# A change to a kernel

A Trainium2 kernel in raw Bass. Each change is traced through the code before it is run; then its result is given, and at the end why.

## The inputs

The reference program's inputs, by name, type and shape:

~~~text
x: float32 [32, 256, 512]
adj: float32 [32, 256, 256]
L0_gnn_router_w: float32 [512, 4]
L0_gnn_router_b: float32 [4]
L0_gnn_expert_w: float32 [4, 512, 512]
L0_gnn_bn_gamma: float32 [4, 512]
L0_gnn_bn_beta: float32 [4, 512]
L1_gnn_Wq: float32 [512, 512]
L1_gnn_Wk: float32 [512, 512]
L1_gnn_Wv: float32 [512, 512]
L1_gnn_Wo: float32 [512, 512]
~~~

## The kernel

This version passes the check below. Parts that the changes do not touch are left out, as marked.

~~~python
from contextlib import ExitStack
import concourse.bass as bass
from concourse import mybir
F32 = mybir.dt.float32
F32R = mybir.dt.float32r
BF16 = mybir.dt.bfloat16
F16 = mybir.dt.float16
U32 = mybir.dt.uint32
ALU = mybir.AluOpType
ACT = mybir.ActivationFunctionType
AX_X = mybir.AxisListType.X
P = 128
B = 32
N = 256
D = 512
E = 4
H = 16
HD = D // H
NT = N // P
KT = D // P
HPT = P // HD
PAIRS = B // 2
SCALE = float(D) ** -0.5
LN_EPS = 1e-5
BN_EPS = 1e-5
BIG = 3.0e38
HALF = KT // 2
VW = 3 * HD + 2
LEAD = 4
FIRST = 4
HILO = ((0, 0), (0, 1), (1, 0))
def build(nc, x, adj, adj_t, router_w, router_b, expert_w, gamma, beta, attn_w, out):
    with ExitStack() as ctx:
        def sem(name):
            return ctx.enter_context(nc.semaphore(name))
        scratch = nc.dram_tensor("out_t_scratch", (B, P, KT * N), F32, kind="Internal").ap()
        x_rows = x.rearrange("b (t p) d -> b p t d", p=P)
        out_rows = out.rearrange("b (t p) d -> b p t d", p=P)
        adj_rows = adj.rearrange("b (t p) m -> b p t m", p=P)
        adj_t_rows = adj_t.rearrange("b (t p) n -> b p t n", p=P)
        expert_rows = expert_w.rearrange("e (k p) d -> e p k d", p=P)
        attn_rows = attn_w.rearrange("w (k p) d -> (w k) p d", p=P)
        def sb(name, shape, dt=F32, stack=ctx):
            return stack.enter_context(nc.sbuf_tensor(name, shape, dt))
        attn_hi = sb("attn_hi", [P, 4 * KT, D], F32R)
        with nc.sbuf_tensor("raw_w", [P, E * KT, D], F32) as raw_w:
            pass
        attn_lo = sb("attn_lo", [P, 4 * KT, D], F32R)
        ident = sb("ident", [P, P])
        ident16 = sb("ident16", [P, P], F16)
        neg_half = sb("neg_half", [P, 2])
        out_moments = sb("out_moments", [P, B, KT, 6])
        top1_row = sb("top1_row", [1, B])
        bn_apply = sb("bn_apply", [P, 2, B, KT])
        def ps(name, shape, dt=F32, stack=ctx):
            return stack.enter_context(nc.psum_tensor(name, shape, dt))
        ident_zero = sem("ident_zero")
        ident_ready = sem("ident_ready")
        small_landed = sem("small_landed")
        raw_w_landed = [sem(f"raw_w_landed{e}") for e in range(E)]
        expert_hi_ready = sem("expert_hi_ready")
        expert_lo_ready = sem("expert_lo_ready")
        pads_ready = sem("pads_ready")
        x_landed = [sem(f"x_landed{u}") for u in range(2)]
        adj_t_landed = [sem(f"adj_t_landed{u}") for u in range(2)]
        attn_raw_landed = sem("attn_raw_landed")
        attn_hi_ready = sem("attn_hi_ready")
        attn_lo_ready = sem("attn_lo_ready")
        partials_ready = sem("partials_ready")
        moments_ready = sem("moments_ready")
        pool_step = sem("pool_step")
        ln_ready = sem("ln_ready")
        h_ready = sem("h_ready")
        ht_in_psum = sem("ht_in_psum")
        ht_hi_ready = sem("ht_hi_ready")
        ht_lo_ready = sem("ht_lo_ready")
        logits_in_psum = sem("logits_in_psum")
        logits_ready = sem("logits_ready")
        best_ready = sem("best_ready")
        index_ready = sem("index_ready")
        support_in_psum = sem("support_in_psum")
        support_hi_ready = sem("support_hi_ready")
        support_lo_ready = sem("support_lo_ready")
        adj_hi_ready = sem("adj_hi_ready")
        adj_ready = sem("adj_ready")
        out_in_psum = sem("out_in_psum")
        out_t_ready = sem("out_t_ready")
        out_moments_ready = sem("out_moments_ready")
        out_t_stored = [sem(f"out_t_stored{u}") for u in range(2)]
        top1_ready = sem("top1_ready")
        top1_spread = sem("top1_spread")
        bn_step = sem("bn_step")
        bn_var_ready = sem("bn_var_ready")
        bn_inv_step = sem("bn_inv_step")
        bn_ready = sem("bn_ready")
        def wait_past(eng, which, value):
            if not isinstance(value, int) or value > 0:
                eng.wait_ge(which, value)
        waits_passed = sem("waits_passed")
        def wait_alone(eng, which, value):
            eng.wait_ge(which, value)
            eng.sem_inc(waits_passed, 1)
        with ExitStack() as one:
# ... lines 104 to 121 left out
            best = sb("best", [1, 8], F32, one)
            index = sb("index", [1, 2, 8], U32, one)
            support_hl = sb("support_hl", [P, 2, NT, D], F32R, one)
            out_t = sb("out_t", [P, 2, KT, N], F32, one)
            ones_row = sb("ones_row", [1, P], F32, one)
            x_flat = x_in[:].rearrange("p u t d -> p (u t d)")
            taken = [0]
            def tmp(*shape):
                size = 1
                for s in shape:
                    size *= s
                taken[0] += size
                names = " ".join("abcd"[:len(shape)])
                return x_flat[:, taken[0] - size:taken[0]].rearrange(f"p ({names}) -> p {names}", **dict(zip("abcd", shape)))
# ... lines 136 to 148 left out
            ps_ht = ps("ps_ht", [P, KT, N], F32, one)
            ps_support = ps("ps_support", [P, NT, D], F32, one)
            ps_out = ps("ps_out", [P, KT, N], F32, one)
            ps_small = ps("ps_small", [P, 512], F32, one)
            block = one.enter_context(nc.Block())
            @block.sync
            def _(sp):
                def load_x(i, u):
                    sp.dma_start(x_in[:, u], x_rows[2 * i + u]).then_inc(x_landed[u], 16)
                def load_adj(i, u):
                    sp.dma_start(adj_t_in[:, u], adj_t_rows[2 * i + u]).then_inc(adj_t_landed[u], 16)
# ... lines 160 to 173 left out
                def pair(i, last):
                    wait_past(sp, attn_lo_ready, i)
                    sp.dma_start(attn_raw[:], attn_rows[i]).then_inc(attn_raw_landed, 16)
                    for u in range(2):
                        b = 2 * i + u
                        if not last:
                            sp.wait_ge(adj_ready, b + 1)
                            load_adj(i + 1, u)
                        if not last and u == 0:
                            sp.wait_ge(h_ready, b + 2)
                            load_x(i + 1, 1)
                        if u == 1 and (not isinstance(i, int) or i < PAIRS - 2):
                            sp.wait_ge(h_ready, b + 2)
                            load_x(i + 2, 0)
                        sp.wait_ge(out_t_ready, b + 1)
                        sp.dma_start(scratch[b], out_t[:, u].rearrange("p k n -> p (k n)")).then_inc(out_t_stored[u], 16)
# ... lines 190 to 197 left out
            def _(pool):
# ... lines 199 to 207 left out
                def normaliser(i, u):
                    b = 2 * i + u
                    wait_past(pool, ln_ready, b)
                    wait_alone(pool, moments_ready, b + 1)
                    pool.tensor_scalar(ln_tmp[:, 0], moments[:, u, :, 1], LN_EPS, 1.0, ALU.add, ALU.mult)
                    pool.tensor_scalar(ln_tmp[:, 1], moments[:, u, :, 0], -1.0, 1.0, ALU.mult, ALU.mult).then_inc(pool_step, 1)
                    pool.wait_ge(pool_step, 2 * b + 1)
                    pool.tensor_tensor(ln_scale[:, u], ln_tmp[:, 0], neg_half[:], ALU.pow).then_inc(pool_step, 1)
                    pool.wait_ge(pool_step, 2 * b + 2)
                    pool.tensor_tensor(ln_shift[:, u], ln_tmp[:, 1], ln_scale[:, u], ALU.mult).then_inc(ln_ready, 1)
                def split_adj(i, u):
                    b = 2 * i + u
                    wait_alone(pool, adj_t_landed[u], 16 * (i + 1))
                    pool.tensor_copy(adj_t_hl[:, u, 0], adj_t_in[:, u]).then_inc(adj_hi_ready, 1)
                    pool.wait_ge(adj_hi_ready, b + 1)
                    pool.tensor_tensor(adj_t_hl[:, u, 1], adj_t_in[:, u], adj_t_hl[:, u, 0].bitcast(F32),
                                       ALU.subtract).then_inc(adj_ready, 1)
                def split_attn(i):
                    wait_alone(pool, attn_raw_landed, 16 * (i + 1))
                    pool.tensor_copy(attn_hi[:, i], attn_raw[:]).then_inc(attn_hi_ready, 1)
                    pool.wait_ge(attn_hi_ready, i + 1)
                    pool.tensor_tensor(attn_lo[:, i], attn_raw[:], attn_hi[:, i].bitcast(F32),
                                       ALU.subtract).then_inc(attn_lo_ready, 1)
                normaliser(0, 0)
                normaliser(0, 1)
                split_adj(0, 0)
                split_adj(0, 1)
                def pair(i, last):
                    for u in range(2):
                        b = 2 * i + u
                        if not last:
                            normaliser(i + 1, u)
                        if u == 0:
                            split_attn(i)
                        if not last:
                            wait_alone(pool, out_in_psum, b + 1)
                            split_adj(i + 1, u)
                pair(0, False)
                with pool.Fori(1, PAIRS - 1) as i:
                    pair(i, False)
                pair(PAIRS - 1, True)
                pool.wait_ge(bn_var_ready, 1)
                pool.tensor_tensor(einv, evar, bn_half[:], ALU.pow).then_inc(bn_inv_step, 1)
            @block.scalar
            def _(act):
                def split_expert(e):
                    act.wait_ge(raw_w_landed[e], 16)
                    for k in range(KT * e, KT * (e + 1)):
                        act.activation(expert_hi[:, k], raw_w[:, k], ACT.Copy).then_inc(expert_hi_ready, 1)
                def normalise(i, u):
                    act.wait_ge(ln_ready, 2 * i + u + 1)
                    for t in range(NT):
                        op = act.activation(h[:, u, t], x_in[:, u, t], ACT.Relu, bias=ln_shift[:, u, t:t + 1],
                                            scale=ln_scale[:, u, t:t + 1])
                    op.then_inc(h_ready, 1)
                def ht_high(i, u):
                    act.wait_ge(ht_in_psum, 2 * i + u + 1)
                    for k in range(KT):
                        act.activation(ht_hl[:, u, 0, k], ps_ht[:, k], ACT.Copy,
                                       accum_out=h_sum[:, u, k:k + 1]).then_inc(ht_hi_ready, 1)
                normalise(0, 0)
                split_expert(0)
                ht_high(0, 0)
                normalise(0, 1)
                for e in range(1, E):
                    split_expert(e)
                def pair(i, last):
                    for u in range(2):
                        b = 2 * i + u
                        ni, nu = (i, 1) if u == 0 else (i + 1, 0)
                        more = u == 0 or not last
                        wait_past(act, out_in_psum, b)
                        for t in range(NT):
                            act.wait_ge(support_in_psum, NT * b + t + 1)
                            act.activation(support_hl[:, 0, t], ps_support[:, t], ACT.Copy).then_inc(support_hi_ready, 1)
                        if more:
                            ht_high(ni, nu)
                        if not last:
                            normalise(i + 1, u)
                        act.wait_ge(out_in_psum, b + 1)
                        wait_past(act, out_t_stored[u], 16 * i)
                        act.activation(out_t[:, u], ps_out[:], ACT.Copy).then_inc(out_t_ready, 1)
                pair(0, False)
                with act.Fori(1, PAIRS - 1) as i:
                    pair(i, False)
                pair(PAIRS - 1, True)
            @block.vector
            def _(dve):
                def row_moments(i, u):
                    wait_past(dve, moments_ready, 2 * i + u)
                    dve.wait_ge(x_landed[u], 16 * (i + 1))
                    for t in range(NT):
                        op = dve.bn_stats(partials[:, t], x_in[:, u, t])
                    op.then_inc(partials_ready, 1)
                    wait_alone(dve, partials_ready, 2 * i + u + 1)
                    for t in range(NT):
                        op = dve.bn_aggr(moments[:, u, t], partials[:, t])
                    op.then_inc(moments_ready, 1)
                def ht_low(i, u):
                    for k in range(0, KT, HALF):
                        dve.wait_ge(ht_hi_ready, KT * (2 * i + u) + k + HALF)
                        dve.tensor_tensor(ht_hl[:, u, 1, k:k + HALF], ps_ht[:, k:k + HALF],
                                          ht_hl[:, u, 0, k:k + HALF].bitcast(F32), ALU.subtract).then_inc(ht_lo_ready, 1)
                def choose(i, u):
                    b = 2 * i + u
                    wait_past(dve, index_ready, b)
                    dve.wait_ge(logits_in_psum, b + 1)
                    dve.scalar_tensor_tensor(out=logits[0:1, 0:E], in0=ps_small[0:1, 0:E], scalar=1.0 / N,
                                             in1=router_bias[:], op0=ALU.mult, op1=ALU.add).then_inc(logits_ready, 1)
                    wait_alone(dve, logits_ready, b + 1)
                    dve.max(best[:], logits[:]).then_inc(best_ready, 1)
                    wait_alone(dve, best_ready, b + 1)
                    dve.max_index(index[:, u], best[:], logits[:]).then_inc(index_ready, 1)
                    dve.wait_ge(index_ready, b + 1)
                    dve.tensor_copy(top1_row[0:1, bass.ds(b, 1)], index[:, u, 0:1]).then_inc(top1_ready, 1)
                step = [0]
                def then(op):
                    step[0] += 1
                    op.then_inc(bn_step, 1)
                    dve.wait_ge(bn_step, step[0])
                def count_graphs():
                    dve.wait_ge(top1_spread, 1)
                    then(dve.tensor_copy(top1_all, ps_small[:, 0:B]))
                    for e in range(E):
                        op = dve.tensor_scalar(onehot[:, e], top1_all, float(e), None, ALU.is_equal)
                    then(op)
                    then(dve.tensor_reduce(ecount, onehot, AX_X, ALU.add))
                    then(dve.tensor_scalar(ecount, ecount, float(N), 1.0, ALU.mult, ALU.max))
                    then(dve.reciprocal(ecount, ecount))
                dve.memset(logits[:], -BIG)
                dve.memset(ones_row[:], 1.0).then_inc(pads_ready, 1)
                dve.wait_ge(pads_ready, 1)
                dve.wait_ge(small_landed, 64)
                row_moments(0, 0)
                row_moments(0, 1)
                ht_low(0, 0)
                for k in range(KT * E):
                    dve.wait_ge(expert_hi_ready, k + 1)
                    dve.tensor_tensor(expert_lo[:, k], raw_w[:, k], expert_hi[:, k].bitcast(F32),
                                      ALU.subtract).then_inc(expert_lo_ready, 1)
                choose(0, 0)
                def pair(i, last):
                    for u in range(2):
                        b = 2 * i + u
                        ni, nu = (i, 1) if u == 0 else (i + 1, 0)
                        more = u == 0 or not last
                        for t in range(NT):
                            dve.wait_ge(support_hi_ready, NT * b + t + 1)
                            dve.tensor_tensor(support_hl[:, 1, t], ps_support[:, t], support_hl[:, 0, t].bitcast(F32),
                                              ALU.subtract).then_inc(support_lo_ready, 1)
                            if t == 0 and not last:
                                row_moments(i + 1, u)
                        if more:
                            ht_low(ni, nu)
                            choose(ni, nu)
                        else:
                            count_graphs()
                        dve.wait_ge(out_t_ready, b + 1)
                        for k in range(KT):
                            op = dve.bn_stats(out_moments[:, b, k], out_t[:, u, k])
                        op.then_inc(out_moments_ready, 1)
                pair(0, False)
                with dve.Fori(1, PAIRS - 1) as i:
                    pair(i, False)
                pair(PAIRS - 1, True)
                dve.wait_ge(out_moments_ready, B)
                m = out_moments[:].rearrange("p b k s -> p s k b")
                half = float(N // 2)
                dve.tensor_tensor(gtmp[:, 0], m[:, 1], m[:, 1], ALU.mult)
                dve.tensor_tensor(gtmp[:, 1], m[:, 4], m[:, 4], ALU.mult)
                then(dve.tensor_tensor(gsum[:, 0], m[:, 1], m[:, 4], ALU.add))
                then(dve.tensor_tensor(gtmp[:, 0], gtmp[:, 0], gtmp[:, 1], ALU.add))
                then(dve.tensor_tensor(gsum[:, 1], m[:, 2], m[:, 5], ALU.add))
                dve.tensor_scalar(gsum[:, 0], gsum[:, 0], half, None, ALU.mult)
                then(dve.scalar_tensor_tensor(out=gsum[:, 1], in0=gtmp[:, 0], scalar=half, in1=gsum[:, 1],
                                              op0=ALU.mult, op1=ALU.add))
                mask = onehot.unsqueeze(2).to_broadcast([P, E, KT, B])
                for s in range(2):
                    then(dve.tensor_tensor(pick, gsum[:, s].unsqueeze(1).to_broadcast([P, E, KT, B]), mask, ALU.mult))
                    then(dve.tensor_reduce(esum[:, s], pick, AX_X, ALU.add))
                for s in range(2):
                    then(dve.tensor_tensor(emean[:, s], esum[:, s], ecount.unsqueeze(2).to_broadcast([P, E, KT]), ALU.mult))
                then(dve.tensor_tensor(etmp, emean[:, 0], emean[:, 0], ALU.mult))
                then(dve.tensor_tensor(evar, emean[:, 1], etmp, ALU.subtract))
                dve.tensor_scalar(evar, evar, BN_EPS, None, ALU.add).then_inc(bn_var_ready, 1)
                dve.wait_ge(bn_inv_step, 1)
                then(dve.tensor_tensor(eab[:, 0], einv, bn_gb[:, 0], ALU.mult))
                then(dve.tensor_tensor(etmp, emean[:, 0], eab[:, 0], ALU.mult))
                then(dve.tensor_tensor(eab[:, 1], bn_gb[:, 1], etmp, ALU.subtract))
                for s in range(2):
                    pv = pick.rearrange("p e k b -> p (e k b)").rearrange("p (b k e) -> p b k e", b=B, k=KT)
                    then(dve.tensor_tensor(pv, onehot.rearrange("p e b -> p b e").unsqueeze(2).to_broadcast([P, B, KT, E]),
                                           eab[:, s].rearrange("p e k -> p k e").unsqueeze(1).to_broadcast([P, B, KT, E]), ALU.mult))
                    then(dve.tensor_reduce(bn_apply[:, s], pv, AX_X, ALU.add))
            @block.tensor
            def _(pe):
                chosen = pe.alloc_register("chosen_expert")
                def transpose_h(i, u):
                    b = 2 * i + u
                    pe.wait_ge(h_ready, b + 1)
                    wait_past(pe, ht_lo_ready, KT // HALF * b)
                    for k in range(KT):
                        for t in range(NT):
                            op = pe.transpose(ps_ht[:, k, t * P:(t + 1) * P], h[:, u, t, k * P:(k + 1) * P], ident[:])
                    op.then_inc(ht_in_psum, 1)
                def route(i, u):
                    b = 2 * i + u
                    pe.wait_ge(ht_hi_ready, KT * (b + 1))
                    wait_past(pe, index_ready, b)
                    for k in range(KT):
                        op = pe.matmul(ps_small[0:1, 0:E], h_sum[:, u, k:k + 1], router[:, k], start=(k == 0), stop=(k == KT - 1))
                    op.then_inc(logits_in_psum, 1)
                def support(i, u, t, w):
                    b = 2 * i + u
                    wait_past(pe, support_lo_ready, NT * b)
                    for n, (s, m) in enumerate(HILO):
                        if (s, m) == (1, 0):
                            pe.wait_ge(ht_lo_ready, KT // HALF * (b + 1))
                        for k in range(KT):
                            weights = (expert_hi, expert_lo)[m]
                            op = pe.matmul(ps_support[:, t], ht_hl[:, u, s, k, t * P:(t + 1) * P],
                                           weights[:, bass.ds(w + k, 1), :].rearrange("p o d -> p (o d)"),
                                           start=(n == 0 and k == 0), stop=(n == 2 and k == KT - 1))
                    op.then_inc(support_in_psum, 1)
                def aggregate(i, u, tiles):
                    b = 2 * i + u
                    if tiles[0] == 0:
                        pe.wait_ge(adj_ready, b + 1)
                        wait_past(pe, out_t_ready, b)
                    for t in range(NT):
                        if tiles[0] == 0:
                            pe.wait_ge(support_lo_ready, NT * b + t + 1)
                        for k in tiles:
                            for n, (s, m) in enumerate(HILO):
                                op = pe.matmul(ps_out[:, k], support_hl[:, s, t, k * P:(k + 1) * P], adj_t_hl[:, u, m, t],
                                               start=(n == 0 and t == 0), stop=(n == 2 and t == NT - 1))
                    if tiles[0] == 1:
                        op.then_inc(out_in_psum, 1)
                pe.wait_ge(ident_ready, 1)
                transpose_h(0, 0)
                pe.wait_ge(small_landed, 64)
                route(0, 0)
                pe.wait_ge(expert_lo_ready, KT * E)
                def pair(i, last):
                    for u in range(2):
                        b = 2 * i + u
                        ni, nu = (i, 1) if u == 0 else (i + 1, 0)
                        more = u == 0 or not last
                        wait_alone(pe, index_ready, b + 1)
                        pe.reg_load(chosen, index[0:1, u, 0:1])
                        w = pe.snap(chosen, min_val=0, max_val=E - 1) * KT
                        support(i, u, 0, w)
                        support(i, u, 1, w)
                        if more:
                            transpose_h(ni, nu)
                        if not more:
                            pe.wait_ge(top1_ready, B)
                            pe.matmul(ps_small[:, 0:B], ones_row[:], top1_row[:], start=True, stop=True).then_inc(top1_spread, 1)
                        aggregate(i, u, (0, HALF))
                        if more:
                            route(ni, nu)
                        aggregate(i, u, (1, HALF + 1))
                pair(0, False)
                with pe.Fori(1, PAIRS - 1) as i:
                    pair(i, False)
                pair(PAIRS - 1, True)
        phase_two(nc, ctx, wait_alone, wait_past, x_rows, adj_rows, scratch, out_rows, attn_hi, attn_lo, ident, ident16, neg_half, bn_apply)
EARLY, MID, LATE = 0.0, 0.25, 0.5
AT_Y = 4 + MID
AT_QK3 = (5 + MID, 6 + MID)
AT_NORM = (5 + LATE, 5 + LATE)
AT_H = (7 + MID, 7 + LATE)
AT_QK = {0: (8 + LATE, 9 + LATE), 1: (13 + LATE, 14 + MID), 2: (15 + MID, 16 + MID)}
AT_V = {0: (10 + MID, 11 + MID), 1: (12 + MID, 12 + MID)}
AT_O = (13 + EARLY, 17 + EARLY)
OUT = {"qk3": (6 + EARLY, 6 + MID), "h0": (7 + EARLY, 7 + MID), "h1": (7 + MID, 7 + LATE),
       "qk0": (9 + EARLY, 9 + MID), "v0": (11 + EARLY, 11 + MID), "v1": (12 + EARLY, 12 + MID), "o0": (13 + EARLY, 13 + EARLY),
       "qk1": (14 + EARLY, 14 + MID), "qk2": (16 + EARLY, 16 + MID), "o1": (17 + EARLY, 17 + EARLY)}
GATHER_LATER = (5,)
AT_PROJECT = {0: (17 + LATE, 18 + MID), 1: (18 + MID, 19 + MID)}
AT_BIAS = 17
AT_APPLY = 18
QK_BANK = (1, 1, 0, 0)
H_BANK = (1, 0)
def phase_two(nc, ctx, wait_alone, wait_past, x_rows, adj_rows, scratch, out_rows, attn_hi, attn_lo, ident, ident16,
              neg_half, bn_apply):
    def sem(name):
        return ctx.enter_context(nc.semaphore(name))
    def sb(name, shape, dt=F32):
        return ctx.enter_context(nc.sbuf_tensor(name, shape, dt))
    def ps(name, shape, dt=F32):
        return ctx.enter_context(nc.psum_tensor(name, shape, dt))
    x_in = sb("x2_in", [P, 2, NT, D])
    y = sb("y", [P, 2, KT, N])
    adj_in = sb("adj_in", [P, NT, N])
    bias = sb("bias", [P, 2, NT, N])
    scale_shift = sb("scale_shift", [P, 2, KT])
    x1 = sb("x1", [P, 2, NT, D])
    partials = sb("partials2", [P, NT, 6])
    moments = sb("moments2", [P, NT, 2])
    ln_tmp = sb("ln_tmp2", [P, 2, NT])
    ln_scale = sb("ln_scale2", [P, NT])
    ln_shift = sb("ln_shift2", [P, NT])
    h2 = sb("h2", [P, NT, D])
    h2t = sb("h2t", [P, 2, KT, N], F32R)
    q = sb("q", [P, 2, 2, KT, N], F32R)
    k_ = sb("k", [P, 2, 2, KT, N], F32R)
    v = sb("v", [P, 2, NT, H, VW], BF16)
    v_rest = sb("v_rest", [P, NT, D])
    a = sb("a", [P, 2, NT, N])
    least = sb("least", [P, 4, NT])
    nonzero = sb("nonzero", [P, 2, NT, H])
    prob = sb("prob", [P, 4, NT, N])
    prob16 = sb("prob16", [P, 4, 2, NT, N], F16)
    pt = sb("pt", [P, 2, 2, NT, N], F16)
    o_raw = sb("o_raw", [P, NT, 2, HD])
    row_sum = sb("row_sum", [P, NT, 2])
    row_scale = sb("row_scale", [P, NT, 2])
    o = sb("o", [P, NT, H, HD])
    ot = sb("ot", [P, 2, KT, N], F32R)
    result = sb("result", [P, 2, NT, D])
    ps_g = ps("ps_g", [P, 2, 512])
    ps_s = ps("ps_s", [P, 2, NT, N])
# ... lines 531 to 574 left out
    def head_at(i, u, h, last):
        if h < 0 or (h >= H and last):
            return None
        if h < H:
            return i, u, h
        return (i, 1, h - H) if u == 0 else (i + 1, 0, h - H)
    def nxt(i, u):
        return (i, 1) if u == 0 else (i + 1, 0)
    def run(eng, slot):
        def pair(i, last):
            for u in range(2):
                for s in range(FIRST, FIRST + H):
                    slot(i, u, s, last and u == 1, last)
        for s in range(-LEAD, FIRST):
            slot(0, 0, s, False, False)
        pair(0, False)
        with eng.Fori(1, PAIRS - 1) as i:
            pair(i, False)
        pair(PAIRS - 1, True)
    block = ctx.enter_context(nc.Block())
    @block.sync
    def _(sp):
        def load(i, u):
            b = 2 * i + u
            sp.dma_start(y[:, u].rearrange("p k n -> p (k n)"), scratch[b]).then_inc(landed[u], 16)
            sp.dma_start(x_in[:, u], x_rows[b]).then_inc(landed[u], 16)
        def load_adj(i, u):
            sp.dma_start(adj_in[:], adj_rows[2 * i + u]).then_inc(adj_landed, 16)
# ... lines 603 to 607 left out
        def pair(i, last):
            for u in range(2):
                b = 2 * i + u
                if not last:
                    sp.wait_ge(x1_ready, NT * (b + 1))
                    load(i + 1, u)
                    sp.wait_ge(bias_ready, b + 2)
                    load_adj(i + 1, u)
                for t in range(NT):
                    sp.wait_ge(result_ready, NT * b + t + 1)
                    sp.dma_start(out_rows[b][:, t], result[:, u, t]).then_inc(stored[u], 16)
# ... lines 619 to 625 left out
    def _(pool):
        def double_adj(i, u):
            b = 2 * i + u
            pool.wait_ge(adj_landed, 16 * (b + 1))
            pool.tensor_tensor(bias[:, u], adj_in[:], adj_in[:], ALU.add).then_inc(bias_ready, 1)
        def apply_bn(i, u):
            b = 2 * i + u
            wait_past(pool, y_ready, b)
            pool.tensor_copy(scale_shift[:], bn_apply[:, :, bass.ds(b, 1)].rearrange("p s o k -> p s (o k)")
                             ).then_inc(scale_shift_ready, 1)
            wait_alone(pool, scale_shift_ready, b + 1)
            wait_alone(pool, landed[u], 32 * (i + 1))
            for k in range(KT):
                op = pool.tensor_scalar(y[:, u, k], y[:, u, k], scale_shift[:, 0, k:k + 1], scale_shift[:, 1, k:k + 1],
                                        ALU.mult, ALU.add)
            op.then_inc(y_ready, 1)
        def normaliser(i, u):
            b = 2 * i + u
            for t in range(NT):
                wait_past(pool, h2_ready[t], b)
            wait_alone(pool, moments_ready, b + 1)
            pool.tensor_scalar(ln_tmp[:, 0], moments[:, :, 1], LN_EPS, 1.0, ALU.add, ALU.mult)
            pool.tensor_scalar(ln_tmp[:, 1], moments[:, :, 0], -1.0, 1.0, ALU.mult, ALU.mult).then_inc(pool_step, 1)
            pool.wait_ge(pool_step, 2 * b + 1)
            pool.tensor_tensor(ln_scale[:], ln_tmp[:, 0], neg_half[:], ALU.pow).then_inc(pool_step, 1)
            pool.wait_ge(pool_step, 2 * b + 2)
            pool.tensor_tensor(ln_shift[:], ln_tmp[:, 1], ln_scale[:], ALU.mult).then_inc(ln_ready, 1)
        def split_v(i, u, t):
            n = NT * (2 * i + u) + t + 1
            rest = v_rest[:, t].rearrange("p (h d) -> p h d", h=H)
            wait_alone(pool, v_rest_ready, n)
            pool.tensor_copy(v[:, u, t, :, HD:2 * HD], rest).then_inc(v2_ready, 1)
            pool.wait_ge(v2_ready, n)
            pool.tensor_tensor(v[:, u, t, :, 2 * HD:3 * HD], rest, v[:, u, t, :, HD:2 * HD],
                               ALU.subtract).then_inc(v3_ready, 1)
        def split_prob(i, u, h):
            g = H * (2 * i + u) + h
            wait_past(pool, pt_in_psum, g - 3)
            wait_alone(pool, exp_ready, g + 1)
            pool.tensor_scalar(prob16[:, h % 4, 0], prob[:, h % 4], 1.0, 1.0, ALU.mult, ALU.mult).then_inc(p_hi_ready, 1)
            pool.wait_ge(p_hi_ready, g + 1)
            pool.tensor_tensor(prob16[:, h % 4, 1], prob[:, h % 4], prob16[:, h % 4, 0], ALU.subtract).then_inc(p_lo_ready, 1)
        double_adj(0, 0)
        apply_bn(0, 0)
# ... lines 670 to 678 left out
        def slot(i, u, s, last, last_pair):
            ni, nu = nxt(i, u)
            if s == AT_Y - MID + 1 and not last:
                normaliser(ni, nu)
            if not last:
                for t in range(NT):
                    if s == AT_V[t][1] - MID + 1:
                        split_v(ni, nu, t)
            if s == AT_BIAS and not last_pair:
                pool.wait_ge(biased_ready, H * (2 * i + u + 1))
                double_adj(i + 1, u)
            if s == AT_APPLY and not last_pair:
                apply_bn(i + 1, u)
            if head := head_at(i, u, s + LEAD, last):
# ... lines 693 to 695 left out
    def _(act):
        def normalise(i, u):
            b = 2 * i + u
            wait_past(act, h2t_in_psum, 2 * b)
            act.wait_ge(ln_ready, b + 1)
            act.activation(h2[:, 0], x1[:, u, 0], ACT.Relu, bias=ln_shift[:, 0:1], scale=ln_scale[:, 0:1]
                           ).then_inc(h2_ready[0], 1)
        def h2t_high(i, u, half):
            act.wait_ge(h2t_in_psum, 2 * (2 * i + u) + half + 1)
            act.activation(h2t[:, 0, 2 * half:2 * half + 2], ps_g[:, H_BANK[half]], ACT.Relu).then_inc(h2t_hi_ready, 1)
        def qk_high(i, u, t):
            act.wait_ge(qk_in_psum, KT * (2 * i + u) + t + 1)
            act.activation(q[:, u, 0, t], ps_g[:, QK_BANK[t], 0:N], ACT.Copy, scale=SCALE)
            act.activation(k_[:, u, 0, t], ps_g[:, QK_BANK[t], N:2 * N], ACT.Copy).then_inc(qk_hi_ready, 1)
        def v_high(i, u, t):
            act.wait_ge(v_in_psum, NT * (2 * i + u) + t + 1)
            act.activation(v[:, u, t, :, 0:HD], ps_g[:, t].rearrange("p (h d) -> p h d", h=H), ACT.Copy).then_inc(v1_ready, 1)
        def ot_high(i, u, half):
            b = 2 * i + u
            wait_past(act, projected, NT * b)
            act.wait_ge(ot_in_psum, 2 * b + half + 1)
            act.activation(ot[:, 0, 2 * half:2 * half + 2], ps_g[:, half], ACT.Copy).then_inc(ot_hi_ready, 1)
        def softmax_exp(i, u, h):
            g = H * (2 * i + u) + h
            wait_past(act, p_lo_ready, g - 3)
            act.wait_ge(biased_ready, g + 1)
            for t in range(NT):
                op = act.activation(prob[:, h % 4, t], a[:, h % 2, t], ACT.Exp, bias=least[:, h % 4, t:t + 1], scale=-1.0)
            op.then_inc(exp_ready, 1)
        def pt_out(i, u, h):
            g = H * (2 * i + u) + h
            wait_past(act, pv_in_psum, g - 1)
            act.wait_ge(pt_in_psum, g + 1)
            act.activation(pt[:, h % 2], ps_pt[:, h % 2], ACT.Copy).then_inc(pt_ready, 1)
        normalise(0, 0)
        for half in range(2):
# ... lines 732 to 737 left out
        def pieces(i, u, at, last):
            ni, nu = nxt(i, u)
            if at == AT_NORM[0] and not last:
                normalise(ni, nu)
            for half in range(2):
                if at == OUT[f"o{half}"][0]:
# ... lines 744 to 748 left out
            for half in range(2):
                if at == OUT[f"h{half}"][0]:
                    h2t_high(ni, nu, half)
            for t in AT_QK:
                if at == OUT[f"qk{t}"][0]:
                    qk_high(ni, nu, t)
            for t in AT_V:
                if at == OUT[f"v{t}"][0]:
                    v_high(ni, nu, t)
        def slot(i, u, s, last, last_pair):
            pieces(i, u, s + EARLY, last)
            if head := head_at(i, u, s + LEAD, last):
                softmax_exp(*head)
            pieces(i, u, s + MID, last)
            if head := head_at(i, u, s + 2, last):
                pt_out(*head)
            pieces(i, u, s + LATE, last)
        run(act, slot)
    @block.vector
    def _(dve):
        def residual_one(i, u):
            b = 2 * i + u
            dve.wait_ge(landed[u], 32 * (i + 1))
            for t in range(NT):
                dve.wait_ge(y_in_psum, NT * b + t + 1)
                dve.scalar_tensor_tensor(out=x1[:, u, t], in0=ps_g[:, t], scalar=0.0, in1=x_in[:, u, t],
                                         op0=ALU.max, op1=ALU.add).then_inc(x1_ready, 1)
        def row_moments(i, u):
            b = 2 * i + u
            wait_past(dve, moments_ready, b)
            wait_past(dve, ln_ready, b)
            dve.wait_ge(x1_ready, NT * (b + 1))
            for t in range(NT):
                op = dve.bn_stats(partials[:, t], x1[:, u, t])
            op.then_inc(partials_ready, 1)
            wait_alone(dve, partials_ready, b + 1)
            for t in range(NT):
                op = dve.bn_aggr(moments[:, t], partials[:, t])
            op.then_inc(moments_ready, 1)
        def normalise(i, u):
            b = 2 * i + u
            wait_past(dve, h2t_in_psum, 2 * b)
            dve.wait_ge(ln_ready, b + 1)
            dve.tensor_scalar(h2[:, 1], x1[:, u, 1], ln_scale[:, 1:2], ln_shift[:, 1:2], ALU.mult, ALU.add
                              ).then_inc(h2_ready[1], 1)
        def h2t_low(i, u, half):
            dve.wait_ge(h2t_hi_ready, 2 * (2 * i + u) + half + 1)
            dve.scalar_tensor_tensor(out=h2t[:, 1, 2 * half:2 * half + 2].rearrange("p k n -> p (k n)"),
                                     in0=ps_g[:, H_BANK[half]], scalar=0.0,
                                     in1=h2t[:, 0, 2 * half:2 * half + 2].rearrange("p k n -> p (k n)").bitcast(F32),
                                     op0=ALU.max, op1=ALU.subtract).then_inc(h2t_lo_ready, 1)
        def qk_low(i, u, t):
            dve.wait_ge(qk_hi_ready, KT * (2 * i + u) + t + 1)
            dve.scalar_tensor_tensor(out=q[:, u, 1, t], in0=ps_g[:, QK_BANK[t], 0:N], scalar=SCALE,
                                     in1=q[:, u, 0, t].bitcast(F32), op0=ALU.mult, op1=ALU.subtract)
            dve.tensor_tensor(k_[:, u, 1, t], ps_g[:, QK_BANK[t], N:2 * N], k_[:, u, 0, t].bitcast(F32),
                              ALU.subtract).then_inc(qk_lo_ready, 1)
        def v_remainder(i, u, t):
            dve.wait_ge(v1_ready, NT * (2 * i + u) + t + 1)
            dve.tensor_tensor(v_rest[:, t].rearrange("p (h d) -> p h d", h=H), ps_g[:, t].rearrange("p (h d) -> p h d", h=H),
                              v[:, u, t, :, 0:HD], ALU.subtract).then_inc(v_rest_ready, 1)
        def add_bias(i, u, h):
            g = H * (2 * i + u) + h
# ... lines 812 to 839 left out
        def ot_low(i, u, half):
            dve.wait_ge(ot_hi_ready, 2 * (2 * i + u) + half + 1)
            dve.tensor_tensor(ot[:, 1, 2 * half:2 * half + 2].rearrange("p k n -> p (k n)"), ps_g[:, half],
                              ot[:, 0, 2 * half:2 * half + 2].rearrange("p k n -> p (k n)").bitcast(F32),
                              ALU.subtract).then_inc(ot_lo_ready, 1)
        def residual_two(i, u, t):
            wait_past(dve, stored[u], 16 * NT * i)
            dve.wait_ge(projected, NT * (2 * i + u) + t + 1)
            dve.tensor_tensor(result[:, u, t], ps_g[:, t], x1[:, u, t], ALU.add).then_inc(result_ready, 1)
# ... lines 849 to 858 left out
        def pieces(i, u, at, last):
            ni, nu = nxt(i, u)
            if at == AT_NORM[1] and not last:
                normalise(ni, nu)
            for half in range(2):
                if at == OUT[f"o{half}"][1]:
# ... lines 865 to 872 left out
            for half in range(2):
                if at == OUT[f"h{half}"][1]:
                    h2t_low(ni, nu, half)
            for t in AT_QK:
                if at == OUT[f"qk{t}"][1]:
                    qk_low(ni, nu, t)
            for t in AT_V:
                if at == OUT[f"v{t}"][1]:
                    v_remainder(ni, nu, t)
        def slot(i, u, s, last, last_pair):
            pieces(i, u, s + EARLY, last)
            if s == AT_Y - MID and not last:
                residual_one(*nxt(i, u))
            if head := head_at(i, u, s + LEAD, last):
                add_bias(*head)
            if s == AT_Y - MID and not last:
                row_moments(*nxt(i, u))
            pieces(i, u, s + MID, last)
            pieces(i, u, s + LATE, last)
            for behind in range(2):
                if (head := head_at(i, u, s - behind, last)) and head[2] % 2 == 1 and behind == (head[2] in GATHER_LATER):
                    gather_two(head[0], head[1], head[2] // 2)
        run(dve, slot)
    @block.tensor
    def _(pe):
        def y_back(i, u):
            b = 2 * i + u
            pe.wait_ge(y_ready, b + 1)
            for t in range(NT):
                wait_past(pe, result_ready, NT * (b - 2) + t + 1)
                for k in range(KT):
                    op = pe.transpose(ps_g[:, t, k * P:(k + 1) * P], y[:, u, k, t * P:(t + 1) * P], ident[:])
                op.then_inc(y_in_psum, 1)
        def transpose_h2(i, u, half):
            b = 2 * i + u
            if half == 0:
                for t in range(NT):
                    pe.wait_ge(h2_ready[t], b + 1)
            else:
                wait_past(pe, qk_lo_ready, KT * b)
            for k in range(2 * half, 2 * half + 2):
                for t in range(NT):
                    c = k % 2 * N + t * P
                    op = pe.transpose(ps_g[:, H_BANK[half], c:c + P], h2[:, t, k * P:(k + 1) * P], ident[:])
            op.then_inc(h2t_in_psum, 1)
        def project_qk(i, u, t, w):
            b = 2 * i + u
            if w == 0 and t == 1:
                pe.wait_ge(v_rest_ready, NT * (b + 1))
            if w == 0 and t == 2:
                wait_past(pe, ot_lo_ready, 2 * b - 1)
            for half in range(2):
                if t == 0 and w == 0:
                    pe.wait_ge(h2t_lo_ready, 2 * b + half + 1)
                for s, m in HILO:
                    for k in range(2 * half, 2 * half + 2):
                        op = pe.matmul(ps_g[:, QK_BANK[t], w * N:(w + 1) * N],
                                       (attn_hi, attn_lo)[s][:, w * KT + k, t * P:(t + 1) * P], h2t[:, m, k],
                                       start=((s, m) == HILO[0] and k == 0), stop=((s, m) == HILO[2] and k == KT - 1))
            if w == 1:
                op.then_inc(qk_in_psum, 1)
        def last_qk(i, u, w, last):
            if w == 0 and last:
                pe.wait_ge(result_ready, NT * (2 * i + u))
            elif w == 0:
                pe.wait_ge(x1_ready, NT * (2 * i + u + 1) + 1)
            project_qk(i, u, KT - 1, w)
        def project_v(i, u, t, half):
            if half == 0 and t == 1:
                pe.wait_ge(qk_lo_ready, KT * (2 * i + u) + 1)
            for s, m in HILO:
                for k in range(2 * half, 2 * half + 2):
                    op = pe.matmul(ps_g[:, t], h2t[:, s, k, t * P:(t + 1) * P], (attn_hi, attn_lo)[m][:, 2 * KT + k],
                                   start=((s, m) == HILO[0] and k == 0), stop=((s, m) == HILO[2] and k == KT - 1))
            if half == 1:
                op.then_inc(v_in_psum, 1)
        def score(i, u, h):
            g = H * (2 * i + u) + h
            wait_past(pe, biased_ready, g - 1)
            pe.wait_ge(qk_lo_ready, KT * (2 * i + u) + h // HPT + 1)
            rows = slice(h % HPT * HD, h % HPT * HD + HD)
            for t in range(NT):
                for n, (s, m) in enumerate(HILO):
                    op = pe.matmul(ps_s[:, h % 2, t], q[rows, u, s, h // HPT, t * P:(t + 1) * P], k_[rows, u, m, h // HPT],
                                   start=(n == 0), stop=(n == 2))
            op.then_inc(scores_in_psum, 1)
        def transpose_prob(i, u, h):
            g = H * (2 * i + u) + h
            wait_past(pe, pt_ready, g - 1)
            pe.wait_ge(p_lo_ready, g + 1)
            for part in range(2):
                for m in range(NT):
                    for t in range(NT):
                        op = pe.transpose(ps_pt[:, h % 2, part, m, t * P:(t + 1) * P],
                                          prob16[:, h % 4, part, t, m * P:(m + 1) * P], ident16[:])
            op.then_inc(pt_in_psum, 1)
        def times_v(i, u, h):
# ... lines 970 to 976 left out
            for t in range(NT):
                c = (2 * t + h % 2) * VW
                for n, (part, m) in enumerate([(part, m) for part in range(2) for m in range(NT)]):
                    op = pe.matmul(ps_o[:, h // 2 % 2, c:c + VW], pt[:, h % 2, part, m, t * P:(t + 1) * P], v[:, u, m, h],
                                   start=(n == 0), stop=(n == 3))
            op.then_inc(pv_in_psum, 1)
        def transpose_o(i, u, half, last):
            b = 2 * i + u
            pe.wait_ge(o_ready, H // 2 * b + 4 * half + 4)
            if last and half == 0:
                pe.wait_ge(qk_lo_ready, KT * (b + 1))
            elif half == 0:
                pe.wait_ge(v_rest_ready, NT * (b + 1) + 1)
            elif not last:
                pe.wait_ge(qk_lo_ready, KT * (b + 1) + 2)
            flat = o[:].rearrange("p t h d -> p t (h d)")
# ... lines 993 to 997 left out
        def project_o(i, u, t, half, last):
            b = 2 * i + u
            if t == 0:
                pe.wait_ge(ot_lo_ready, 2 * b + half + 1)
            if t == 0 and half == 0 and not last:
                pe.wait_ge(qk_lo_ready, KT * (b + 1) + 3)
            for s, m in HILO:
                for k in range(2 * half, 2 * half + 2):
                    op = pe.matmul(ps_g[:, t], ot[:, s, k, t * P:(t + 1) * P], (attn_hi, attn_lo)[m][:, 3 * KT + k],
                                   start=((s, m) == HILO[0] and k == 0), stop=((s, m) == HILO[2] and k == KT - 1))
            if half == 1:
                op.then_inc(projected, 1)
# ... lines 1010 to 1021 left out
        def pieces(i, u, at, last):
            ni, nu = nxt(i, u)
            if at in AT_O:
                transpose_o(i, u, AT_O.index(at), last)
            if at in AT_QK3:
                last_qk(i, u, AT_QK3.index(at), last)
            for t in AT_PROJECT:
                for half in range(2):
# ... lines 1030 to 1033 left out
            if at == AT_Y:
                y_back(ni, nu)
            if at in AT_H:
                transpose_h2(ni, nu, AT_H.index(at))
            for t in AT_QK:
                if at in AT_QK[t]:
                    project_qk(ni, nu, t, AT_QK[t].index(at))
            for t in AT_V:
                for half in range(2):
                    if at == AT_V[t][half]:
                        project_v(ni, nu, t, half)
        def slot(i, u, s, last, last_pair):
            pieces(i, u, s + EARLY, last)
            if head := head_at(i, u, s + LEAD, last):
                score(*head)
            pieces(i, u, s + MID, last)
            if head := head_at(i, u, s, last):
                times_v(*head)
            if head := head_at(i, u, s + 2, last):
                transpose_prob(*head)
            pieces(i, u, s + LATE, last)
        run(pe, slot)
def kernel(**inputs):
# ... lines 1057 to 1059 left out
    def tiled(a):
        return a.reshape(E, KT, P).transpose(2, 0, 1)
# ... lines 1062 to 1074 left out
    args = [nc.dram_tensor(name, a.shape, mybir.dt.from_np(a.dtype), kind="ExternalInput").ap() for name, a in arrays.items()]
    out = nc.dram_tensor("out", (B, N, D), F32, kind="ExternalOutput").ap()
# ... lines 1077 to 1079 left out
~~~

## The check

Each version is built for the chip and then run in the instruction-level simulator with its race detector on. The run must end, and the outputs must be finite and agree with the reference within bounds. A version can fail by a data race, a semaphore race, a deadlock, NaN or inf, wrong values, a read of memory that it has not written, or a refusal by the build. The simulator fills memory that was never written with NaN and refuses most reads of bytes that still belong to an earlier tile. The race detector takes semaphore waits and drains, with what follows from them, as order. Queue order serves between TensorE's matmuls and transposes, except in the row-tile case below; on another engine it does not order a compute instruction's write after an earlier compute instruction's read, whatever the distance. It also counts as data races, when nothing orders them, two engines on one PSUM bank and 32-partition quadrant, reads included; two matmuls from different row tiles of one tiling mode into one bank and quadrant; and two Pool instructions in which different Q7 cores both read or both write the same 16 partitions, the cores being counted from each operand's start partition. A wait on an engine's compute instruction covers its earlier compute instructions. Most reads of SBUF or PSUM bytes last written under another tensor's name are refused, padding included.

## Change 1, to the kernel above

~~~diff
--- before.py
+++ after.py
@@ -28,6 +28,8 @@
 VW = 3 * HD + 2
 LEAD = 4
 FIRST = 4
+SUPPORT_PIECES = ((0, slice(0, D)), (1, slice(0, D // 2)), (1, slice(D // 2, D)))
+SP = len(SUPPORT_PIECES)
 HILO = ((0, 0), (0, 1), (1, 0))
 def build(nc, x, adj, adj_t, router_w, router_b, expert_w, gamma, beta, attn_w, out):
     with ExitStack() as ctx:
@@ -280,8 +282,8 @@
                         for t in range(NT):
                             act.wait_ge(support_in_psum, NT * b + t + 1)
                             act.activation(support_hl[:, 0, t], ps_support[:, t], ACT.Copy).then_inc(support_hi_ready, 1)
-                        if more:
-                            ht_high(ni, nu)
+                            if t == 0 and more:
+                                ht_high(ni, nu)
                         if not last:
                             normalise(i + 1, u)
                         act.wait_ge(out_in_psum, b + 1)
@@ -351,14 +353,15 @@
                         b = 2 * i + u
                         ni, nu = (i, 1) if u == 0 else (i + 1, 0)
                         more = u == 0 or not last
-                        for t in range(NT):
+                        for n, (t, cols) in enumerate(SUPPORT_PIECES):
                             dve.wait_ge(support_hi_ready, NT * b + t + 1)
-                            dve.tensor_tensor(support_hl[:, 1, t], ps_support[:, t], support_hl[:, 0, t].bitcast(F32),
-                                              ALU.subtract).then_inc(support_lo_ready, 1)
-                            if t == 0 and not last:
+                            dve.tensor_tensor(support_hl[:, 1, t, cols], ps_support[:, t, cols],
+                                              support_hl[:, 0, t, cols].bitcast(F32), ALU.subtract).then_inc(support_lo_ready, 1)
+                            if n == 0 and not last:
                                 row_moments(i + 1, u)
+                            if n == 0 and more:
+                                ht_low(ni, nu)
                         if more:
-                            ht_low(ni, nu)
                             choose(ni, nu)
                         else:
                             count_graphs()
@@ -410,6 +413,9 @@
                         for t in range(NT):
                             op = pe.transpose(ps_ht[:, k, t * P:(t + 1) * P], h[:, u, t, k * P:(k + 1) * P], ident[:])
                     op.then_inc(ht_in_psum, 1)
+                def take_index(i, u):
+                    wait_alone(pe, index_ready, 2 * i + u + 1)
+                    pe.reg_load(chosen, index[0:1, u, 0:1])
                 def route(i, u):
                     b = 2 * i + u
                     pe.wait_ge(ht_hi_ready, KT * (b + 1))
@@ -419,7 +425,7 @@
                     op.then_inc(logits_in_psum, 1)
                 def support(i, u, t, w):
                     b = 2 * i + u
-                    wait_past(pe, support_lo_ready, NT * b)
+                    wait_past(pe, support_lo_ready, SP * b)
                     for n, (s, m) in enumerate(HILO):
                         if (s, m) == (1, 0):
                             pe.wait_ge(ht_lo_ready, KT // HALF * (b + 1))
@@ -435,9 +441,9 @@
                         pe.wait_ge(adj_ready, b + 1)
                         wait_past(pe, out_t_ready, b)
                     for t in range(NT):
-                        if tiles[0] == 0:
-                            pe.wait_ge(support_lo_ready, NT * b + t + 1)
                         for k in tiles:
+                            if tiles[0] == 0:
+                                pe.wait_ge(support_lo_ready, SP * b + (1 if t == 0 else 2 + k // HALF))
                             for n, (s, m) in enumerate(HILO):
                                 op = pe.matmul(ps_out[:, k], support_hl[:, s, t, k * P:(k + 1) * P], adj_t_hl[:, u, m, t],
                                                start=(n == 0 and t == 0), stop=(n == 2 and t == NT - 1))
@@ -448,24 +454,25 @@
                 pe.wait_ge(small_landed, 64)
                 route(0, 0)
                 pe.wait_ge(expert_lo_ready, KT * E)
+                take_index(0, 0)
                 def pair(i, last):
                     for u in range(2):
                         b = 2 * i + u
                         ni, nu = (i, 1) if u == 0 else (i + 1, 0)
                         more = u == 0 or not last
-                        wait_alone(pe, index_ready, b + 1)
-                        pe.reg_load(chosen, index[0:1, u, 0:1])
                         w = pe.snap(chosen, min_val=0, max_val=E - 1) * KT
                         support(i, u, 0, w)
+                        if more:
+                            transpose_h(ni, nu)
                         support(i, u, 1, w)
                         if more:
-                            transpose_h(ni, nu)
-                        if not more:
+                            route(ni, nu)
+                        else:
                             pe.wait_ge(top1_ready, B)
                             pe.matmul(ps_small[:, 0:B], ones_row[:], top1_row[:], start=True, stop=True).then_inc(top1_spread, 1)
                         aggregate(i, u, (0, HALF))
                         if more:
-                            route(ni, nu)
+                            take_index(ni, nu)
                         aggregate(i, u, (1, HALF + 1))
                 pair(0, False)
                 with pe.Fori(1, PAIRS - 1) as i:
~~~

### Trace

1. The diff in order.
   - New constants: `SUPPORT_PIECES` (t=0 whole; t=1 columns 0:256; t=1 columns 256:512) and `SP` = 3.
   - ScalarE: `ht_high(ni, nu)` moves between the two `support_hl[:, 0, t]` copies. It touches `ps_ht`, `ht_hl`, `h_sum`, `ht_hi_ready`.
   - VectorE: the support remainder becomes three pieces, three `support_lo_ready` increments per graph. `ht_low` moves to after piece 0 and `row_moments`.
   - TensorE: new `take_index`. `support` waits `SP * b`. `aggregate` waits per k.
   - TensorE pair: `transpose_h` goes between the supports, `route` before the first aggregate, and the index load to the previous graph's iteration, with `take_index(0, 0)` ahead of the loop.

2. Counts on `support_lo_ready`. Graph b leaves the value at 3b+3. `support(b)` waits `SP * b`: 0 (skipped) for b=0, 3 for b=1, 93 for b=31. Every earlier piece has then finished reading `ps_support`, and each piece had waited for the ScalarE copy, so both readers are covered. Both users of the count, `support` and `aggregate`, were converted. Only VectorE increments it, in queue order.

3. Does the finer wait in `aggregate` cover the columns read? For tiles (0, 2): t=0 waits 3b+1, which is piece 0, all 512 columns. At t=1, k=0 waits 3b+2 (columns 0:256, reads 0:128). At t=1, k=2 waits 3b+3 (columns 256:512, reads 256:384). The tiles (1, 3) do not wait, but TensorE has already passed 3b+3. The hi half is written whole before `support_hi_ready` reaches 2b+2, which pieces 1 and 2 wait for. Covered.

4. `support_hl` overwrite. ScalarE in iteration b first runs `wait_past(act, out_in_psum, b)`, so `aggregate(b-1)` is complete, and it had itself waited for 3(b-1)+3. Thus neither TensorE nor the VectorE subtractions still read the hi half. VectorE's lo write waits for `support_hi_ready`, which ScalarE increments after that wait. The early `ht_high` does not weaken this, since the wait stays in front of the t loop.

5. `ps_ht` and `ht_hl` with the earlier transpose. `transpose_h(b+1)` waits `h_ready` b+2 and `ht_lo_ready` 2(b+1). The second says `ht_low(b)` has finished both halves, and each half came after ScalarE's reads. Could ScalarE and VectorE meet in a `ps_ht` bank? k=0,1 lie in bank 0 and k=2,3 in bank 1 of that 4 KiB tensor. `ht_low` at k=0 waits 4(b+1)+2, after ScalarE has read both k of that bank; k=2 waits 4(b+1)+4. No meeting.

6. Does `ht_high(b+1)` now overwrite `ht_hl` while `support(b, 1)` runs? They overlap in time, but the write goes to slot nu = 1-u and the support reads slot u. The last reader of slot nu was `support(b-1)`, ahead of `transpose_h(b+1)` on TensorE. The Trainium skill's TensorE page states that matmuls start and complete in program order, so `ht_in_psum` b+2 covers it. `h_sum[:, nu]` was last read by `route(b-1)`, earlier still. VectorE's write into the lo half follows through `ht_hi_ready`.

7. `h[:, u]` is rewritten by `normalise(b+2)`. Its last reader is `transpose_h(b)` in iteration b-1. ScalarE passed `ht_in_psum` b+2 in `ht_high(b+1)` first, so the slot is free.

8. `route(b+1)` earlier: is `ps_small` or `h_sum` ready? It waits `ht_hi_ready` 4(b+2), the last `ht_high(b+1)` increment, and `index_ready` b+1, meaning `choose(b)` has read its logits. On the last graph the `else` branch waits `top1_ready` 32, which comes after `choose(31)`. Closed.

9. Index load. `take_index(0, 0)` waits `index_ready` 1, from `choose(0, 0)` in the VectorE prelude. At b=0 the load takes index slot 1 after `index_ready` 2; inside the loop, i=14, u=1 takes graph 30; `pair(15)` takes 31 at u=0 and none at u=1. Each `pe.snap(chosen` follows its load, including across the loop edge, and `w` is used only in the two supports before the next reload.
   Could `choose(b+2)` overwrite slot u before the load of graph b? It needs `logits_in_psum` b+3 from `route(b+2)`, two iterations after the load. VectorE's own `tensor_copy` of the index is ordered by `support_lo_ready` through TensorE's `support(b+1)` wait and that same route.

10. Deadlock, middle iteration b=4. TensorE: support(4,0) needs `support_lo_ready` 12 and `ht_lo_ready` 10, both from iteration 3; transpose 5 needs `h_ready` 6, set in iteration 3; support(4,1) needs nothing new. ScalarE: copy t=0, `ht_high(5)`, copy t=1. VectorE: piece 0, `row_moments(6)`, `ht_low(5)`, pieces 1 and 2, `choose(5)`.
    `ht_low(5)` depends only on the transpose, which precedes support(4,1), so pieces 1 and 2 are reached. `route(5)` needs `ht_hi_ready` 24. `choose(5)` needs `logits_in_psum` 6, so `take_index(5)` is released, and only then do tiles (1, 3) run and `out_in_psum` reach 5. VectorE waits on `out_t_ready` only after `choose`. `row_moments(6)` needs x slot 0, loaded by SP in iteration 3 after `h_ready` 5. Pool's normaliser needs only `row_moments`. No cycle.

11. Last pair: at b=31 `more` is false, so ScalarE copies both halves, VectorE runs three pieces then `count_graphs`, and TensorE issues the spread before both aggregates. `top1_spread` does not depend on an aggregate, so it completes. At b=30 `ht_high`, `ht_low`, `route` and `take_index` all run for graph 31.

12. Other operands. Banks: `ps_support[:, t]` is one bank per t, so support(b,1) writes bank 1 while ScalarE and VectorE read bank 0. The split t=1 reads come after ScalarE's copy. `ps_out` accumulation is still one open group per bank. The new slices are contiguous fp32 columns, one PSUM input each, legal for VectorE. `attn_lo` may lie over `raw_w`; `split_attn(0)` still follows `normaliser(1, 0)`, which needs `row_moments(1, 0)`, after VectorE's prelude. The preamble loads are left out and unchanged; the decision does not hang on them.

13. Weighing: no uncovered access, miscount or cycle came out. The riskiest new access is the column-wise read of `support_hl[:, 1, 1]`, closed by `SP * b + (1 if t == 0 else 2 + k // HALF)`. Next is the early index load, closed by `wait_alone(pe, index_ready, 2 * i + u + 1)`. The forecast is a pass; what remains uncertain is a subtle effect of the loop-carried register.

Verdict before the run: it passes the check (chance of passing: 88 in 100).

### Result

The version passed the check.

## Why change 1 passed

A near version failed with a data race:

~~~text
PsumBankConflict: PSUM bank conflict (core 0): DVE READ(ps_support) and the earlier Activation READ(ps_support) both use PSUM bank 3, partitions 0-31, and nothing orders them: the earlier instruction is Activation instruction #31 and engine DVE is only synchronized with Activation instructions through #30.
Prior Instruction I-378 : ACT Activation wait:S[support_in_psum]>=2 out=[dt.float32r@support_hl_set+768:[[2048, 128], [1, 256]]] in=[dt.float32@ps_support_set+768:[[1024, 128], [1, 256]], 0, 1, 0] func=ActivationFunctionType.Copy  update:S[support_hi_ready]++1
[cut]
~~~

From that version to this one:

~~~diff
--- before.py
+++ after.py
@@ -280,9 +280,8 @@
                         more = u == 0 or not last
                         wait_past(act, out_in_psum, b)
-                        for n, (t, cols) in enumerate(SUPPORT_PIECES):
+                        for t in range(NT):
                             act.wait_ge(support_in_psum, NT * b + t + 1)
-                            act.activation(support_hl[:, 0, t, cols], ps_support[:, t, cols], ACT.Copy
-                                           ).then_inc(support_hi_ready, 1)
-                            if n == 0 and more:
+                            act.activation(support_hl[:, 0, t], ps_support[:, t], ACT.Copy).then_inc(support_hi_ready, 1)
+                            if t == 0 and more:
                                 ht_high(ni, nu)
                         if not last:
@@ -356,5 +355,5 @@
                         more = u == 0 or not last
                         for n, (t, cols) in enumerate(SUPPORT_PIECES):
-                            dve.wait_ge(support_hi_ready, SP * b + n + 1)
+                            dve.wait_ge(support_hi_ready, NT * b + t + 1)
                             dve.tensor_tensor(support_hl[:, 1, t, cols], ps_support[:, t, cols],
                                               support_hl[:, 0, t, cols].bitcast(F32), ALU.subtract).then_inc(support_lo_ready, 1)
~~~

The easiest place to break was the split of graph b's t=1 remainder. `ps_support[:, 1]` is 512 fp32 columns, one whole 2 KiB bank, so both column pieces lie in the bank that ScalarE copies from. Disjoint columns do not help: the check counts two engines on one PSUM bank and 32-partition quadrant as a race, reads included.

The version holds because ScalarE still copies the whole bank in one instruction and VectorE waits for it with `dve.wait_ge(support_hi_ready, NT * b + t + 1)`. For b=0 the copies raise the count to 1 and 2, and the three pieces wait for 1, 2 and 2. No subtraction reads the t=1 bank before ScalarE's read of it is complete.

The near version also cut the ScalarE copy into pieces and waited `SP * b + n + 1`. Piece 1 then waited for 2, the first half's copy, while ScalarE still had the second half to read. The message shows that copy: I-378, offset 768, 256 columns, bank 3, with VectorE synchronized only through Activation #30. The other party is likely VectorE's piece over columns 0:256; its range is not printed.

The Trainium skill's PSUM page measures ScalarE-read against VectorE-read on one bank and quadrant as a `PSUM_COLLISION`, even at disjoint columns, so the checker and the page agree. The chip was not run.

The trace in hindsight. The forecast was right. Step 12's "The split t=1 reads come after ScalarE's copy" decided it, with step 3's count of 2b+2 for pieces 1 and 2. Step 13 nevertheless ranked the `aggregate` read of `support_hl` as riskiest, while the near run points to the bank shared by ScalarE and VectorE.

Step 10 is false in "Pool's normaliser needs only `row_moments`": it also has `wait_past(pool, ln_ready, b)`, and Pool's queue ahead of it waits on `out_in_psum` in `pair` and on `adj_t_landed` in `split_adj`. For graph 6 that means `out_in_psum` 4, from iteration 3, so no cycle follows. Step 10 is also too narrow in "`ht_low(5)` depends only on the transpose": it waits for `ht_hi_ready` from ScalarE's `ht_high(5)`, which stands behind the t=0 copy and so behind support(4,0). That support also precedes support(4,1), so the conclusion holds.

The pass settles for the simulator step 13's doubt about the loop-carried register. Step 12 left the preamble loads open as left-out lines; nothing rested on them.

To carry over. When a PSUM read is split by columns so that a second engine can start earlier, check that the first engine has finished every read of that whole bank and quadrant, not just of the matching columns.
